# A change to a kernel

A Trainium2 kernel in raw Bass. Each change is traced through the code before it is run; then its result is given, and at the end why.

## The inputs

From the reference program:

~~~python
kernel_name = 'mk_xattn_ffn_d2_seqx_r8_6c1c96'
~~~

The reference program's inputs, by name, type and shape:

~~~text
x: float32 [4, 256, 512]
ctx_4096: float32 [4, 1601, 512]
L0_xattn_wq: float32 [512, 512]
L0_xattn_wk: float32 [128, 512]
L0_xattn_wv: float32 [128, 512]
L0_xattn_wo: float32 [512, 512]
L0_xattn_ln_w: float32 [512]
L0_ffn_A_w: float32 [512, 512]
L0_ffn_B_w: float32 [512, 512]
L0_ffn_Wq_w: float32 [16, 512]
L0_ffn_keys: float32 [64, 16]
L1_xattn_Wq: float32 [1536, 512]
L1_xattn_Wk: float32 [384, 512]
L1_xattn_Wv: float32 [384, 512]
L1_xattn_Wo: float32 [512, 1536]
L1_ffn_rmsnorm_weight: float32 [512]
L1_ffn_Wg: float32 [1376, 512]
L1_ffn_Wu: float32 [1376, 512]
L1_ffn_Wd: float32 [512, 1376]
~~~

## The kernel

This version passes the check below. Parts that the changes do not touch are left out, as marked.

~~~python
from contextlib import ExitStack
import numpy as np
import concourse.bass as bass
from concourse import mybir
F32 = mybir.dt.float32
F16 = mybir.dt.float16
ACT = mybir.ActivationFunctionType
ALU = mybir.AluOpType
AX = mybir.AxisListType.X
P = 128
B, QL, D = 4, 256, 512
CTX = 1601
DC = D // P
TOK = B * QL
# ... lines 15 to 23 left out
class Layer:
    def __init__(self, heads, kv, hd, latents_are_keys, parts, scales):
        self.H, self.G, self.HD = heads, kv, hd
        self.R = heads // kv
# ... lines 28 to 34 left out
        self.sq, self.sk, self.sv, self.so = scales
        self.stacked = parts == 1
# ... lines 37 to 42 left out
def wait(eng, sem, value):
    if not (isinstance(value, int) and value <= 0):
        eng.wait_ge(sem, value)
def chunks(n, step):
    return [(a, min(step, n - a)) for a in range(0, n, step)]
def split_items(src, dst, scale):
    _, _, nchunk, width = dst.shape
    per = max(m for m in range(1, nchunk + 1) if nchunk % m == 0 and m * width <= CTX)
    return [(src.rearrange("(c p) n -> p c n", p=P)[:, c:c + per, :], dst[:, 0, c:c + per, :],
             dst[:, 1, c:c + per, :], scale, per, width) for c in range(0, nchunk, per)]
def attention(nc, L, x_sb, id32, id16, ctxT, wqkv, wo, ln_w, tag, x_in=None, own=(), later=()):
    G, R, T, CO, VW, HD = L.G, L.R, L.T, L.CO, L.VW, L.HD
# ... lines 55 to 59 left out
    RQ = R * QL
# ... lines 61 to 63 left out
    lift = float(np.log(BOOST) * HD ** 0.5) if BOOST else 0.0
# ... lines 65 to 68 left out
    if L.stacked:
        first = tokens + queries + sum(keys, [])
    else:
        first = sum(keys[1:], []) + tokens + keys[0] + queries
# ... lines 73 to 76 left out
    by_act = [k in "TKQVA" for k, _ in groups]
    by_dve = [k in "TKQAO" or (k == "V" and not L.stacked) for k, _ in groups]
    NA, ND, NG = sum(by_act), sum(by_dve), len(groups)
    early = NKQP - 2 if L.stacked else NKQP + 2
    opening, done = [("P", i) for i in range(early)], 0
    for i in range(early, len(first)):
        opening.append(("P", i))
        upto = cdiv(JOBS * (i - early + 1), len(first) - early)
        opening += [("M", k) for k in range(done, upto)]
        done = upto
# ... lines 87 to 126 left out
    sb = lambda name, shape, dt: ctx.enter_context(nc.sbuf_tensor(f"{tag}_{name}", shape, dt))
    sem = lambda name: ctx.enter_context(nc.semaphore(f"{tag}_{name}"))
    with ctx:
        wqT, wkT, wvT = wqkv
        woT = sb("woT", [P, 2, CO, D], F16)
        stage = sb("stage", [P, 2, CTX], F32)
        hT = sb("hT", [P, 2, DC, S_KEY], F16)
        q_raw = sb("q", [P, G, (1 if L.stacked else 2) * RQ], F16)
        q_tile = q_raw[:, :, :].rearrange("p g (s n) -> p s g n", n=RQ)
        if L.stacked:
            k_tile = sb("k", [P, 1, G, L.NK], F16)
            k_flat = sb("k_flat", [P, 2, L.NK], F16)
            q_flat = sb("q_flat", [P, 2, L.NQ, QL], F16)
            v_all = sb("v", [P, T, G, VW], F32)
# ... lines 141 to 145 left out
        else:
            k_raw = sb("k", [P, 2, G * L.NK], F16)
            k_tile = k_raw[:, :, :].rearrange("p s (g n) -> p s g n", g=G)
            v_all = sb("v", [P, 2, T, G, VW], F16)
            p32 = sb("p32", [P, 2, BANK], F32)
            p_buf = sb("p", [P, 2, 2, RQ], F16)
            attn_g = q_raw[:, :, :].bitcast(F32)[:, :, 0:QT * R * HD].rearrange("p g (j n) -> p g j n", j=QT)
            aT_raw = k_raw[:, 1, 0:2 * CO * QL]
            per_g = R * HD // P
# ... lines 155 to 163 left out
        std = sb("std", [P, QT], F32)
        rstd = sb("rstd", [P, QT], F32)
        mpart = sb("mpart", [P, R * QT, NC], F32)
        negm = sb("negm", [P, R * QT], F32)
        mm = sb("mm", [P, R * QT, 2], F16)
        rec = sb("rec", [P, R * QT], F32)
        psum = ctx.enter_context(nc.psum_tensor(f"{tag}_ps", [P, 8, BANK], F32))
        oT = psum[:, 4:5, :] if L.stacked else psum[:, 3:5, :]
# ... lines 172 to 182 stand in the diff
        s_std = sem("std_ready")
        s_xn = sem("xn_ready")
        s_pg = sem("product")
        s_ga = sem("act_took")
        s_gd = sem("dve_took")
        s_kq = sem("kq_placed")
        s_kd, s_qd = sem("k_in_dram"), sem("q_in_dram")
        s_vg = sem("v_placed")
# ... lines 191 to 193 left out
        s_sh = sem("shift_turned")
        s_shc = sem("shift_placed")
        s_st = sem("st")
        s_exp = sem("exp")
        s_plo = sem("p_lo")
        s_pv = sem("pv")
        s_half = sem("oT_half")
        s_otc = [sem(f"oT_taken{k}") for k in range(2)]
# ... lines 202 to 215 stand in the diff
        def shaped(ap, m):
            return ap.rearrange("p (c n) -> p c n", c=1) if len(ap.shape) == 2 else ap
        NKQ = 16 * 3 * (1 + L.NQ) if L.stacked else 0
        last_of = {k: max(i for i, g in enumerate(groups) if g[0] == k) + 1 for k in "KQ"}
        if L.stacked:
            k_dram = nc.dram_tensor(f"{tag}_k_parts", (2, P, L.NK), F16, kind="Internal").ap()
            q_dram = nc.dram_tensor(f"{tag}_q_parts", (2, P, L.NQ * QL), F16, kind="Internal").ap()
        def pieces(kind, at, bank):
            if kind == "K":
# ... lines 225 to 229 left out
                return [(bank[0:HD, 0:KCH[n][1]], [k_tile[0:HD, s, m, cols] for s in range(2)]),
                        (bank[HD:P, 0:KCH[n][1]], [k_tile[part:part + P - HD, s, 3, cols] for s in range(2)])]
# ... lines 232 to 235 left out
            for u in range(qper):
                g, m = divmod(qper * at + u, 3)
                part = 32 * m
                src = bank[:, u * QL:(u + 1) * QL]
                out += [(src[0:HD, :], [q_tile[0:HD, s, g, m * QL:(m + 1) * QL] for s in range(2)]),
                        (src[HD:P, :], [q_tile[part:part + P - HD, s, g, 3 * QL:4 * QL] for s in range(2)])]
            return out
        def run_phases(eng, phase):
            phase(0, 0, plan[0], True, True)
            if LOOP:
                with eng.Fori(0, LOOP) as i:
                    phase(2 * i + 1, 1, plan[1], True, False)
                    phase(2 * i + 2, 0, plan[2], True, False)
            for g in range(1 + 2 * LOOP, G):
# ... lines 250 to 256 stand in the diff
            def load_x(n):
                if x_in is not None:
                    t0, t1 = (QT, TT) if n else (0, QT)
# ... lines 260 to 275 stand in the diff
                sp.wait_ge(s_gd, b * ND + sum(by_dve[:last_of["Q"]]))
                for part in range(2):
# ... lines 278 to 284 stand in the diff
                        sp.dma_start(q_tile[s * HD:(s + 1) * HD, 0, :, m * QL:(m + 1) * QL],
                                     q_dram[part][:, m * QL:(m + 1) * QL].rearrange("(g d) q -> d g q", d=HD)
                                     ).then_inc(s_kq, 16)
                sp.wait_ge(s_gd, b * ND + sum(by_dve[:last_of["K"]]))
                for part in range(2):
                    sp.dma_start(k_dram[part], k_flat[:, part, :]).then_inc(s_kd, 16)
                sp.wait_ge(s_kd, (b + 1) * 32)
                for s, part in enumerate((0, 0, 1)):
                    sp.dma_start(k_tile[s * HD:(s + 1) * HD, 0, :, :],
                                 k_dram[part].rearrange("(g d) n -> d g n", d=HD)).then_inc(s_kq, 16)
            if L.stacked:
                place_kq(0, False)
            with sp.Fori(1, B) as b:
                for c in range(DC):
                    sp.wait_ge(s_ctx, b * DC + c - 1)
                    sp.dma_start(stage[:, c % 2, :], ctxT[b, c * P:(c + 1) * P, :]).then_inc(s_w[c % 2], 16)
                if L.stacked:
                    place_kq(b, True)
            for i, (src, _, _, _, m, width) in enumerate(later):
                sp.wait_ge(s_ctx, B * DC + i - 1)
                sp.dma_start(stage_of(i, m, width), src).then_inc(s_w[i % 2], 16)
        @block.gpsimd
        def _(pool):
            sets = [(one[:, :], 1.0)]
# ... lines 309 to 315 stand in the diff
            for n, (ap, value) in enumerate(sets):
                wait(pool, s_const, n)
                if value is None:
                    pool.affine_select(out=ap[:, :], in_=ap[:, :], compare_op=ALU.not_equal, fill=1.0, base=0,
                                       pattern=[[-1, P]], channel_multiplier=1).then_inc(s_const, 1)
                else:
# ... lines 322 to 344 stand in the diff
                act.wait_ge(s_var, count)
                act.activation(std[:, :], var[:, :], ACT.Sqrt).then_inc(s_std, 1)
            root(1)
            for i, (_, hi, _, scale, m, width) in enumerate(items):
                act.wait_ge(s_w[i % 2], 16 * (i // 2 + 1))
                act.activation(shaped(hi, m), stage_of(i, m, width), ACT.Copy, scale=scale).then_inc(s_hi, 1)
            with act.Fori(0, B) as b:
                def take(i):
                    kind, at = groups[i]
                    bank = psum[:, i % NP, :]
                    act.wait_ge(s_pg, b * NG + i + 1)
                    if kind == "T":
                        act.activation(hT[:, 0, :, at * P:(at + 1) * P],
                                       bank.rearrange("p (c n) -> p c n", c=DC), ACT.Copy).then_inc(s_ga, 1)
                    elif kind in "KQ":
                        for src, dst in pieces(kind, at, bank):
                            ins = act.activation(dst[0], src, ACT.Copy, scale=1.0 / (L.sk if kind == "K" else L.sq))
                        ins.then_inc(s_ga, 1)
                    elif kind == "V":
                        if at == 0:
                            act.wait_ge(s_const, NVC)
                        n = L.rows(at)
                        dst = v_all[0:n, at, :, 0:HD] if L.stacked else v_all[0:n, 0, at, :, 0:HD]
                        act.activation(dst, bank[0:n, 0:L.KV].rearrange("p (g d) -> p g d", g=G),
                                       ACT.Copy, scale=1.0 / L.sv).then_inc(s_ga, 1)
                    elif kind == "A":
# ... lines 371 to 376 left out
                def place_shift(turns, g):
                    for kind, dh, k, bank, _ in turns:
                        if kind == "S":
                            act.wait_ge(s_sh, 2 * (b * G + g + dh) + k + 1)
                            act.activation(q_tile[SHIFT:KR, 0, g + dh, k * BANK:(k + 1) * BANK],
                                           mx[SHIFT:KR, bank, :], ACT.Copy).then_inc(s_shc, 1)
                def place_v(g, par):
                    act.activation(v_g[:, par, :, :], v_all[:, :, g, :], ACT.Copy).then_inc(s_vg, 1)
                def phase(g, par, turns, more, start):
                    for t in range(T):
# ... lines 387 to 391 left out
                        for h in range(2):
                            act.wait_ge(s_st, 2 * e + h + 1)
                            src = psum[0:n, score_bank(par, t, h), :]
                            cols = slice(h * BANK, (h + 1) * BANK)
                            if L.stacked:
                                act.activation(p_buf[0:n, buf, cols], src, ACT.Exp,
                                               scale=float(HD) ** -0.5).then_inc(s_exp, 1)
                            else:
                                if not (start and t == 0):
                                    act.wait_ge(s_plo, 2 * e + h - 1)
                                act.activation(p32[0:n, h, :], src, ACT.Exp, scale=float(HD) ** -0.5)
                                act.activation(p_buf[0:n, buf, 0, cols], src, ACT.Exp,
                                               scale=float(HD) ** -0.5).then_inc(s_exp, 1)
                        if more and t == 4 and L.stacked:
                            place_v(g + 1, 1 - par)
                        place_shift(turns[t], g)
                    if L.stacked:
                        act.wait_ge(s_pv, b * (G * T) + g * T + T)
                        dst, src = scratch[:, 0:QL], oT[:, 0, 0:QL]
                    else:
# ... lines 412 to 417 stand in the diff
                    place_v(0, 0)
                run_phases(act, phase)
                for i in range(len(first), NG):
                    if by_act[i]:
                        take(i)
                root(b + 2)
        NSTEPS = QT + 1 + (QT if lnw is not None else 0)
        STEPS = NSTEPS + G * 4
        @block.vector
        def _(dve):
# ... lines 428 to 433 left out
            def variances(batch, b):
# ... lines 435 to 440 left out
                if lnw is None:
                    dve.tensor_scalar(var[:, :], mv[:, :, 1], LN_EPS, None, ALU.add).then_inc(s_var, 1)
                else:
                    dve.tensor_scalar(var[:, :], mv[:, :, 1], 1.0 + RMS_EPS, RMS_EPS * LN_EPS, ALU.mult,
                                      ALU.add).then_inc(s_var, 1)
            def normalise(batch, b, count):
# ... lines 447 to 449 left out
                for j in range(QT):
                    ins = dve.tensor_scalar(xn[:, j, :], x_sb[:, batch * QT + j, :], mv[:, j, 0:1], rstd[:, j:j + 1],
                                            ALU.subtract, ALU.mult)
# ... lines 453 to 455 left out
                        after(ins)
                if lnw is not None:
                    settle(b)
                    for j in range(QT):
                        dve.tensor_tensor(xn[:, j, :], xn[:, j, :], lnw[:, :], ALU.mult).then_inc(s_xn, 1)
            if x_in is not None:
                dve.wait_ge(s_x[0], 16)
            variances(0, 0)
# ... lines 464 to 475 stand in the diff
                    kind, at = groups[i]
                    bank = psum[:, i % NP, :]
                    if kind == "O":
                        dve.wait_ge(s_pg, b * NG + i + 1)
                        dve.scalar_tensor_tensor(x_sb[:, b * QT + at, :], bank, 1.0 / L.so,
                                                 x_sb[:, b * QT + at, :], ALU.mult, ALU.add).then_inc(s_gd, 1)
                        return
                    dve.wait_ge(s_ga, b * NA + sum(by_act[:i + 1]))
                    if kind == "T":
                        src, scale = bank.rearrange("p (c n) -> p c n", c=DC), 1.0
                        hi, lo = (hT[:, s, :, at * P:(at + 1) * P] for s in range(2))
                    elif kind in "KQ":
                        for src, (hi, lo) in pieces(kind, at, bank):
                            ins = dve.scalar_tensor_tensor(lo, src, 1.0 / (L.sk if kind == "K" else L.sq), hi,
                                                           ALU.mult, ALU.subtract)
                        ins.then_inc(s_gd, 1)
                        return
                    elif kind == "V":
                        n = L.rows(at)
                        src, scale = bank[0:n, 0:L.KV].rearrange("p (g d) -> p g d", g=G), 1.0 / L.sv
                        hi, lo = (v_all[0:n, s, at, :, 0:HD] for s in range(2))
                    else:
                        j, n = at
                        src, scale = bank.rearrange("p (c n) -> p c n", c=4), 1.0
                        hi, lo = (aT[:, s, 4 * n:4 * n + 4, j * P:(j + 1) * P] for s in range(2))
                    dve.scalar_tensor_tensor(lo, src, scale, hi, ALU.mult, ALU.subtract).then_inc(s_gd, 1)
# ... lines 502 to 506 left out
                def shift(g, base, k):
# ... lines 508 to 510 left out
                    dve.tensor_scalar(mm[:, :, 0], negm[:, :], lift, None, ALU.add).then_inc(s_step, 1)
                    dve.wait_ge(s_step, base + k + 2)
                    dve.scalar_tensor_tensor(mm[:, :, 1], negm[:, :], lift, mm[:, :, 0], ALU.add,
                                             ALU.subtract).then_inc(s_m, 1)
                def norm(turns, g, base):
# ... lines 516 to 518 left out
                    for kind, dh, k, bank, _ in turns:
# ... lines 520 to 522 left out
                        width = P // R if L.stacked else VW
                        o.append(mx[:, bank, 0:4 * width].rearrange("p (m n) -> p m n", m=4))
                        dve.reciprocal(rec[:, 4 * k:4 * k + 4].rearrange("p (m o) -> p m o", o=1),
                                       o[k][:, :, HD:HD + 1]).then_inc(s_step, 1)
                        head = g + dh
                    dve.wait_ge(s_step, base + 2)
                    for k in range(2):
                        rk = rec[:, 4 * k:4 * k + 4]
                        if L.stacked:
                            dst = attn[:, k, bass.ds(head * (R * HD), R * HD)].rearrange("p (r d) -> p r d", r=R)
                            src = o[k][:, :, 0:HD]
                            by = rk.rearrange("p (m o) -> p m o", o=1).to_broadcast([P, R, HD])
                        else:
                            dst = attn_g[:, head, :, 2 * k * HD:(2 * k + 2) * HD].rearrange("p j (r d) -> p r j d", r=2)
                            src = o[k][:, :, 0:HD].rearrange("p (r j) d -> p r j d", r=2)
                            by = rk.rearrange("p (r j o) -> p r j o", r=2, o=1).to_broadcast([P, 2, QT, HD])
                        dve.tensor_tensor(dst, src, by, ALU.mult).then_inc(s_norm, 1)
                follows = (b + 1) & (B - 1)
                for what, i in opening:
# ... lines 542 to 547 left out
                    elif by_dve[i]:
                        take(i)
                before = b * STEPS + step[0]
                shift(0, before, 0)
                step[0] += 4 * G
                def phase(g, par, turns, more, start):
                    here = before + 2 + g * 4 - (0 if start else 2)
                    for t in range(T):
                        if not L.stacked:
                            n, buf = L.rows(t), (par + t) % 2
                            for h in range(2):
                                dve.wait_ge(s_exp, 2 * (b * (G * T) + g * T + t) + h + 1)
                                cols = slice(h * BANK, (h + 1) * BANK)
                                dve.tensor_tensor(p_buf[0:n, buf, 1, cols], p32[0:n, h, :],
                                                  p_buf[0:n, buf, 0, cols], ALU.subtract).then_inc(s_plo, 1)
                        if more and t == TS:
                            shift(g + 1, here, 0 if start else 2)
                        for kind, dh, k, bank, _ in turns[t]:
                            if kind == "M":
                                maximum(g + dh, k, bank)
                            elif kind == "O" and k == 0:
# ... lines 569 to 573 left out
                norm(closing_turns, G - 1, before + 2 + (G - 1) * 4)
# ... lines 575 to 581 left out
        def _(pe):
            PASSES = ((0, 0), (0, 1), (1, 0))
            wait(pe, s_const, NID)
            with pe.Fori(0, B) as b:
                def product(i):
                    kind, at = groups[i]
                    bank = psum[:, i % NP, :]
                    if i >= NP:
                        if by_dve[i - NP]:
                            pe.wait_ge(s_gd, b * ND + sum(by_dve[:i - NP + 1]))
                        else:
                            pe.wait_ge(s_ga, b * NA + sum(by_act[:i - NP + 1]))
                    if kind == "K" and (i == 0 or groups[i - 1][0] != "K"):
                        pe.wait_ge(s_ctx, b * DC + DC)
                    if kind == "T":
                        pe.wait_ge(s_xn, b * QT + at + 1)
                        for c in range(DC):
# ... lines 599 to 605 stand in the diff
                            m, n = at
                            a, ln = KCH[n]
                            for o, (c, wp, xp) in enumerate(ops):
                                ins = pe.matmul(bank[:, 0:ln], wkT[:, wp, c, m * P:(m + 1) * P],
                                                hT[:, xp, c, L.K0 + a:L.K0 + a + ln],
                                                start=o == 0, stop=o == len(ops) - 1)
                        elif kind == "Q":
                            for u in range(qper):
                                m = at * qper + u
                                for o, (c, wp, xp) in enumerate(ops):
# ... lines 616 to 618 left out
                        else:
                            n = L.rows(at)
                            for o, (c, wp, xp) in enumerate(ops):
                                ins = pe.matmul(bank[0:n, 0:L.KV], hT[:, xp, c, L.K0 + at * P:L.K0 + at * P + n],
                                                wvT[:, wp, c, :], start=o == 0, stop=o == len(ops) - 1)
                    elif kind == "A":
                        j, n = at
                        for c in range(4):
# ... lines 627 to 633 stand in the diff
                            for wp, xp in PASSES:
                                ins = pe.matmul(bank, aT[:, xp, c, at * P:(at + 1) * P], woT[:, wp, c, :],
                                                start=o == 0, stop=o == 3 * CO - 1)
                                o += 1
                    ins.then_inc(s_pg, 1)
                def take_turn(turn, g, begun=True):
                    kind, dh, k, bank, last = turn
                    h = g + dh
                    if last is not None:
# ... lines 643 to 645 left out
                        elif kind0 == "S":
# ... lines 647 to 649 left out
                    if kind == "M":
                        m, n = chunk_of(h if begun else None, k)
                        a, ln = KCH[n]
                        if L.stacked and not begun:
                            qm, km = q_flat[0:HD, 0, m // QT, m % QT * P:(m % QT + 1) * P], k_flat[0:HD, 0, a:a + ln]
                        else:
                            qm, km = q_tile[0:SHIFT, 0, h, m * P:(m + 1) * P], k_tile[0:SHIFT, 0, h, a:a + ln]
                        pe.matmul(mx[:, bank, 0:ln], qm, km, start=True, stop=True).then_inc(s_mx, 1)
                    elif kind == "S":
# ... lines 659 to 674 left out
                def score_T(g, t, par, start):
# ... lines 676 to 680 left out
                    for h in range(2):
                        if not (start and 2 * t + h < NST):
                            pe.wait_ge(s_exp, 2 * e + h + 1 - NST)
                        for o, (kp, qp) in enumerate(passes):
                            kr = KR if o == 0 else HD
                            ins = pe.matmul(psum[0:n, score_bank(par, t, h), :], k_tile[0:kr, kp, g, t * P:t * P + n],
                                            q_tile[0:kr, qp, g, h * BANK:(h + 1) * BANK],
                                            start=o == 0, stop=o == len(passes) - 1)
                        ins.then_inc(s_st, 1)
                def p_v(g, t, par, start):
# ... lines 691 to 703 left out
                    else:
                        pe.wait_ge(s_plo, 2 * e + 2)
                        for h in range(2):
# ... lines 707 to 710 left out
                            for o, (vp, pp) in enumerate(((1, 0), (0, 0), (0, 1))):
                                ins = pe.matmul(oT[0:VW, h, :], v_all[0:n, vp, t, g, :],
# ... lines 713 to 715 left out
                for what, i in opening:
# ... lines 717 to 719 left out
                    if L.stacked:
                        if i % (R * QT) == 0:
                            n = groups.index(("K", (0, i // (R * QT))))
                            pe.wait_ge(s_ga, b * NA + sum(by_act[:n + 1]))
                    elif i == 0:
                        pe.wait_ge(s_const, NCONST)
                        pe.wait_ge(s_gd, b * ND + sum(by_dve[:NKQP]))
# ... lines 727 to 729 left out
                pe.wait_ge(s_ga, b * NA + sum(by_act[:len(first)]))
                pe.wait_ge(s_gd, b * ND + sum(by_dve[:len(first)]))
                pe.wait_ge(s_const, NCONST)
# ... lines 733 to 735 left out
                def phase(g, par, turns, more, start):
                    for t in range(T):
                        if t + 1 < T:
                            score_T(g, t + 1, par, start)
                        elif more:
# ... lines 741 to 751 left out
def routed_ffn(nc, x_sb, ident32, wA, wB, wR, keysT, tag):
# ... lines 753 to 755 left out
    SW = 64.0
    NEG = -3.0e38
    ctx = ExitStack()
    sb = lambda name, shape, dt: ctx.enter_context(nc.sbuf_tensor(f"{tag}_{name}", shape, dt))
    sem = lambda name: ctx.enter_context(nc.semaphore(f"{tag}_{name}"))
    with ctx:
        wr32 = sb("wr32", [P, DC, RD], F32)
        wa32 = sb("wa32", [P, DC, NB], F32)
        wb32 = sb("wb32", [P, NBC, D], F32)
        keys = sb("keys", [RD, E], F32)
        wr = sb("wr", [P, 2, DC, RD], F16)
        wa = sb("wa", [P, 2, DC, NB], F16)
        wb = sb("wb", [P, 2, NBC, D], F16)
        xn = sb("xn", [P, TT, D], F32)
        xT = sb("xT", [P, 2, DC, TOK], F16)
# ... lines 771 to 780 left out
        psum = ctx.enter_context(nc.psum_tensor(f"{tag}_ps", [P, 8, BANK], F32))
# ... lines 782 to 785 left out
        s_hi, s_lo = sem("hi"), sem("lo")
# ... lines 787 to 797 left out
        def _(sp):
            for n, (dst, src) in enumerate(((wr32, wR), (wa32, wA), (wb32, wB))):
                sp.dma_start(dst[:, :, :], src.rearrange("(c p) n -> p c n", p=P)).then_inc(s_in[n], 16)
            sp.dma_start(keys[:, :], keysT).then_inc(s_in[3], 16)
        @block.scalar
        def _(act):
            def high(n):
                act.wait_ge(s_in[n], 16)
                act.activation(pairs[n][1][:, 0, :, :], pairs[n][0][:, :, :], ACT.Copy, scale=SW).then_inc(s_hi, 1)
# ... lines 807 to 815 left out
            for n in range(TOK // BANK):
                act.wait_ge(s_q, n + 1)
                act.activation(qT[:, n * BANK:(n + 1) * BANK], psum[0:RD, QB + n, :], ACT.Copy,
                               scale=1.0 / SW).then_inc(s_qc, 1)
# ... lines 820 to 826 left out
        def _(dve):
            def low(n):
                dve.wait_ge(s_hi, n + 1)
                dve.scalar_tensor_tensor(pairs[n][1][:, 1, :, :], pairs[n][0][:, :, :], SW, pairs[n][1][:, 0, :, :],
                                         ALU.mult, ALU.subtract).then_inc(s_lo, 1)
# ... lines 832 to 837 left out
            dve.tensor_scalar(var[:, :], mv[:, :, 1], LN_EPS, None, ALU.add).then_inc(s_var, 1)
# ... lines 839 to 841 left out
            for i in range(TT):
                dve.tensor_scalar(xn[:, i, :], x_sb[:, i, :], mv[:, i, 0:1], rstd[:, i:i + 1], ALU.subtract,
                                  ALU.mult).then_inc(s_xn, 1)
            low(0)
            for i in range(TT):
                dve.wait_ge(s_xhi, i + 1)
                dve.tensor_tensor(xT[:, 1, :, i * P:(i + 1) * P], blocks(i % NXB), xT[:, 0, :, i * P:(i + 1) * P],
                                  ALU.subtract).then_inc(s_xlo, 1)
# ... lines 850 to 857 left out
            dve.tensor_tensor(diff[:, :, :], sc[:, :, :], top[:, :, 0, 0:1].to_broadcast([P, TT, E]),
                              ALU.subtract).then_inc(s_diff, 1)
# ... lines 860 to 871 left out
            dve.tensor_tensor(gm[:, :, :], ex[:, :, :], mask[:, :, :], ALU.mult)
            dve.drain()
            dve.tensor_reduce(total[:, :], gm[:, :, :], AX, ALU.add)
# ... lines 875 to 877 left out
            dve.scalar_tensor_tensor(gate[:, :, :], gm[:, :, :], SCALING / SW,
                                     inv[:, :].rearrange("p (t o) -> p t o", o=1).to_broadcast([P, TT, E]), ALU.mult,
                                     ALU.mult)
            dve.drain()
            def gated(i):
                dve.wait_ge(s_z, i + 1)
                gi = gate[:, bass.ds(i, 1), :].rearrange("p t e -> p (t e)").rearrange("p (e o) -> p e o", o=1)
                dve.tensor_tensor(zg[:, :, :], psum[:, ZB, :].rearrange("p (e r) -> p e r", r=RANK),
                                  gi.to_broadcast([P, E, RANK]), ALU.mult).then_inc(s_zg, 1)
            def z_low(i):
                dve.wait_ge(s_zhi, i + 1)
                dve.tensor_tensor(zT[:, 1, :, :], blocks(ZTB), zT[:, 0, :, :], ALU.subtract).then_inc(s_zlo, 1)
            def result(i):
                dve.wait_ge(s_y, i + 1)
                dve.scalar_tensor_tensor(x_sb[:, i, :], psum[:, YB, :], 1.0 / SW, x_sb[:, i, :], ALU.mult,
                                         ALU.add).then_inc(s_x, 1)
# ... lines 894 to 907 left out
        def _(pe):
            ops = [(c, wp, xp) for c in range(DC) for wp, xp in ((0, 0), (0, 1), (1, 0))]
            for i in range(TT):
                pe.wait_ge(s_xn, i + 1)
                wait(pe, s_xlo, i - NXB + 1)
                for c in range(DC):
                    ins = pe.transpose(psum[:, i % NXB, c * P:(c + 1) * P], xn[:, i, c * P:(c + 1) * P], ident32)
                ins.then_inc(s_xT, 1)
            pe.wait_ge(s_lo, 1)
            for n in range(TOK // BANK):
                pe.wait_ge(s_xlo, (n + 1) * BANK // P)
                for o, (c, wp, xp) in enumerate(ops):
# ... lines 920 to 922 left out
            def z_of(i):
                for o, (c, wp, xp) in enumerate(ops):
# ... lines 925 to 934 left out
            pe.wait_ge(s_lo, 2)
            z_of(0)
            pe.wait_ge(s_lo, 3)
# ... lines 938 to 943 left out
            def result(i):
                pe.wait_ge(s_zlo, i + 1)
                for o, (c, wp, xp) in enumerate(ops):
# ... lines 947 to 957 left out
def int8_ffn(nc, x_sb, ident32, ident16, norm_w, Wg, Wu, Wd, out, tag):
    I = Wg.shape[0]
# ... lines 960 to 966 left out
    sb = lambda name, shape, dt: ctx.enter_context(nc.sbuf_tensor(f"{tag}_{name}", shape, dt))
    sem = lambda name: ctx.enter_context(nc.semaphore(f"{tag}_{name}"))
    with ctx:
        wgT = sb("wgT", [P, DC, I], F16)
        wuT = sb("wuT", [P, DC, I], F16)
# ... lines 972 to 975 left out
        groups, items, at = [], [], 0
        for W, dst, row in ((Wg, wgT, wsg), (Wu, wuT, wsu), (Wd, wdT, wsd)):
            width = W.shape[1]
            per = HB // cdiv(width, P) or 1
            for a, n in chunks(W.shape[0] // P, per) + [(W.shape[0] // P, 0)]:
                rows, n = (P, n) if n else (W.shape[0] - a * P, 1)
                if rows:
                    groups.append(dict(src=W[a * P:a * P + n * rows, :], dst=dst, col=a * P, rows=rows, n=n,
                                       width=width, at=at, first=len(items)))
                    items += [(row, a * P + k * P, rows) for k in range(n)]
                    at += n * width
        NG, NI, RAW = len(groups), len(items), at
        turns = [(g, a, m) for g, G in enumerate(groups) for a, m in chunks(cdiv(G["width"], P), HB // G["n"])]
        last_turn = [max(k for k, t in enumerate(turns) if t[0] == g) for g in range(NG)]
        spans = []
        for n, (row, col, rows) in enumerate(items):
# ... lines 992 to 998 left out
        wmax = sb("wmax", [P, NI], F32)
        wscale = sb("wscale", [P, NI], F32)
        winv = sb("winv", [P, NI], F32)
# ... lines 1002 to 1008 left out
        xqT = sb("xqT", [P, TT, DC, P], F16)
# ... lines 1010 to 1017 left out
        psum = ctx.enter_context(nc.psum_tensor(f"{tag}_ps", [P, 8, BANK], F32))
# ... lines 1019 to 1033 left out
        XTN = HB // DC
# ... lines 1035 to 1037 left out
        def raw_group(g):
            G = groups[g]
            return raw[0:G["rows"], G["at"]:G["at"] + G["n"] * G["width"]]
        def quant_group(g):
            G = groups[g]
            return quant[0:G["rows"], g % 3, 0:G["n"] * G["width"]]
# ... lines 1044 to 1052 left out
        def _(sp):
            sp.dma_start(nw[:, :], norm_w.partition_broadcast(P)).then_inc(s_nw, 16)
            for g, G in enumerate(groups):
                sp.dma_start(raw_group(g).rearrange("p (t n) -> p t n", t=G["n"]),
                             G["src"].rearrange("(t p) n -> p t n", t=G["n"])).then_inc(s_raw[g], 16)
            with sp.Fori(0, TT) as i:
                sp.wait_ge(s_x, i + 1)
                sp.dma_start(out[bass.ds(i * P, P), :], x_sb[:, i, :]).then_inc(s_out, 16)
            sp.wait_ge(s_out, 16 * TT)
        @block.gpsimd
        def _(pool):
# ... lines 1064 to 1069 left out
            for g, G in enumerate(groups):
                rows = G["rows"]
                pool.wait_ge(s_winv, g + 1)
                for n in range(G["first"], G["first"] + G["n"]):
                    wait(pool, s_scaled, n - 3)
                    pool.tensor_scalar(diag[0:rows, n % 4, 0:rows], ident32[0:rows, 0:rows],
                                       wscale[0:rows, n:n + 1], None, ALU.mult).then_inc(s_diag, 1)
            def multiply(i, par):
                pool.wait_ge(s_silu, i + 1)
                pool.wait_ge(s_up, i + 1)
                pool.tensor_tensor(hid[:, par, :], gate[:, par, :], up[:, par, :], ALU.mult).then_inc(s_hid, 1)
# ... lines 1081 to 1085 left out
        def _(act):
# ... lines 1087 to 1096 left out
            def place_row(s):
                row, col, n, _ = spans[s]
# ... lines 1099 to 1101 left out
            for g, G in enumerate(groups):
                act.wait_ge(s_winv, g + 1)
                for n in range(G["n"]):
                    part = raw[0:G["rows"], G["at"] + n * G["width"]:G["at"] + (n + 1) * G["width"]]
                    ins = act.activation(part, part, ACT.Copy, bias=ROUND,
                                         scale=winv[0:G["rows"], G["first"] + n:G["first"] + n + 1])
# ... lines 1108 to 1114 left out
                if g == XROUND:
                    act.wait_ge(s_xratio, 1)
                    for i in range(TT):
                        ins = act.activation(y[:, i, :], y[:, i, :], ACT.Copy, bias=ROUND, scale=xratio[:, i:i + 1])
                    ins.then_inc(s_xround, 1)
                if XCLIP + 1 < g <= XCLIP + 1 + NXT:
                    n = g - XCLIP - 2
                    act.wait_ge(s_xT, n + 1)
                    act.activation(xqT[:, n * XTN:(n + 1) * XTN, :, :],
                                   half(XT + n % 2)[:, :].rearrange("p (t c n) -> p t c n", t=XTN, c=DC),
# ... lines 1125 to 1129 left out
            def silu(i, par):
                act.wait_ge(s_gate, i + 1)
                act.activation(gate[:, par, :], gate[:, par, :], ACT.Silu, scale=column(xs, i)).then_inc(s_silu, 1)
            def rounding(k, par):
                act.wait_ge(s_hratio, k + 1)
                act.activation(hid[:, par, :], hid[:, par, :], ACT.Copy, bias=ROUND,
                               scale=column(hratio, k)).then_inc(s_hround, 1)
# ... lines 1137 to 1158 left out
        def _(dve):
# ... lines 1160 to 1164 left out
            def weight_scale(g):
# ... lines 1166 to 1170 left out
                step(dve.tensor_scalar(wscale[0:G["rows"], at], wmax[0:G["rows"], at], 1.0 / QMAX, FLOOR, ALU.mult,
                                       ALU.max))
                dve.reciprocal(winv[0:G["rows"], at], wscale[0:G["rows"], at]).then_inc(s_winv, 1)
            def weight_clip(g):
# ... lines 1175 to 1177 left out
                step(dve.tensor_scalar(quant_group(g), raw_group(g), ROUND, QMAX, ALU.subtract, ALU.min))
# ... lines 1179 to 1185 left out
            dve.tensor_scalar(var[:, :], mv[:, :, 1], 1.0 + EPS, EPS * LN_EPS, ALU.mult, ALU.add).then_inc(s_var, 1)
# ... lines 1187 to 1189 left out
            for g in range(NG):
                weight_scale(g)
                if g < TT // 2:
                    for i in (2 * g, 2 * g + 1):
                        step(dve.scalar_tensor_tensor(y[:, i, :], x_sb[:, i, :], mv[:, i, 0:1], nw[:, :],
                                                      ALU.subtract, ALU.mult))
                        step(dve.tensor_reduce(ymax[:, i:i + 1], y[:, i, :], AX, ALU.max,
                                               apply_absolute_value=True))
                if g == TT // 2:
                    step(dve.tensor_tensor(yn[:, :], ymax[:, :], norm[:, :], ALU.mult))
                    step(dve.tensor_scalar(xs[:, :], yn[:, :], 1.0 / QMAX, FLOOR, ALU.mult, ALU.max))
                    step(dve.reciprocal(xinv[:, :], xs[:, :]))
                    dve.tensor_tensor(xratio[:, :], xinv[:, :], norm[:, :], ALU.mult).then_inc(s_xratio, 1)
                    step(dve.tensor_scalar(xs127[:, :], xs[:, :], 1.0 / QMAX, None, ALU.mult))
                if g == XCLIP:
                    dve.wait_ge(s_xround, 1)
                    step(dve.tensor_scalar(xq[:, :, :], y, ROUND, QMAX, ALU.subtract, ALU.min))
# ... lines 1207 to 1213 left out
            def gate_of(i, par):
                dve.wait_ge(s_g, i + 1)
                dve.tensor_tensor(gate[:, par, :], psum[:, 0:UP, :].rearrange("p a n -> p (a n)")[:, 0:I], wsg[:, :],
                                  ALU.mult).then_inc(s_gate, 1)
            def up_of(i, par):
                dve.wait_ge(s_u, i + 1)
                dve.tensor_tensor(up[:, par, :], psum[:, UP:UP + 3, :].rearrange("p a n -> p (a n)")[:, 0:I],
                                  wsu[:, :], ALU.mult).then_inc(s_up, 1)
            def scale_of(k, par, base=0):
# ... lines 1223 to 1225 left out
                step(dve.tensor_scalar(at(hs), at(hmax), at(xs127), FLOOR, ALU.mult, ALU.max), base)
                step(dve.reciprocal(at(hinv), at(hs)), base)
                dve.tensor_scalar(at(hratio), at(hinv), at(xs), None, ALU.mult).then_inc(s_hratio, 1)
            def clip_of(k, par, base=0):
                dve.wait_ge(s_hround, k + 1)
                step(dve.tensor_scalar(hq[:, par, 0:I], hid[:, par, :], ROUND, QMAX, ALU.subtract, ALU.min), base)
                dve.tensor_scalar(hq[:, par, 0:I], hq[:, par, 0:I], -QMAX, None, ALU.max).then_inc(s_hq, 1)
            def result_of(k, base=0):
                dve.wait_ge(s_y, k + 1)
                step(dve.scalar_tensor_tensor(res[:, :], psum[:, Y, :], column(hs, k), wsd[:, :], ALU.mult, ALU.mult), base)
                dve.tensor_tensor(x_sb[:, k, :], res[:, :], x_sb[:, k, :], ALU.add).then_inc(s_x, 1)
            def tile(i, par):
                before, steps[0] = steps[0], before_loop
# ... lines 1239 to 1246 left out
                steps[0] = before + DSTEPS * (TT - 2) // 2
# ... lines 1248 to 1260 left out
        def _(pe):
            pe.wait_ge(s_ones, NMS)
            k = 0
            for g, G in enumerate(groups):
                if XCLIP < g <= XCLIP + NXT:
                    n = g - XCLIP - 1
                    pe.wait_ge(s_xq, 1)
                    wait(pe, s_xTc, n - 1)
                    for t in range(XTN):
                        for c in range(DC):
                            at = (t * DC + c) * P
# ... lines 1272 to 1274 left out
                rows, wide = G["rows"], G["width"]
                pe.wait_ge(s_wq, g + 1)
                while k < len(turns) and turns[k][0] == g:
                    a, m = turns[k][1:]
                    wait(pe, s_placed, k - NTURN + 1)
                    for c in range(m):
                        for n in range(G["n"]):
                            at, src = (c * G["n"] + n) * P, n * wide + (a + c) * P
                            ins = pe.transpose(half(TURN + k % NTURN)[:, at:at + rows],
                                               quant[0:rows, g % 3, src:src + P], ident16[0:rows, 0:rows])
                    ins.then_inc(s_turned, 1)
                    k += 1
                for n in range(G["first"], G["first"] + G["n"]):
                    s = next(s for s in range(NS) if n in spans[s][3])
                    if n == spans[s][3][0]:
                        wait(pe, s_placed_row, s - NSCALE + 1)
                    at = items[n][1] - spans[s][1]
# ... lines 1292 to 1297 left out
            def product(i, weights, bank, done):
                for n, (a, m) in enumerate(ICH):
                    for c in range(DC):
                        ins = pe.matmul(psum[:, bank + n, 0:m], xqT[:, i, c, :], weights[:, c, a:a + m],
                                        start=c == 0, stop=c == DC - 1)
                ins.then_inc(done, 1)
# ... lines 1304 to 1327 left out
            def head():
                for i in range(2):
                    wait(pe, s_gate, i)
                    product(i, wgT, 0, s_g)
                    wait(pe, s_up, i)
# ... lines 1333 to 1340 left out
def build(nc, a, out, upto=4, start=0):
    with ExitStack() as ctx:
# ... lines 1343 to 1346 left out
        if start in (1, 3):
            import numpy
            s_pre = ctx.enter_context(nc.semaphore("pre"))
            with nc.Block() as block:
                @block.sync
                def _(sp):
                    sp.dma_start(x_sb[:, :, :], a["x"].rearrange("(t p) n -> p t n", p=P)).then_inc(s_pre, 16)
                    sp.dma_start(id32[:, :], a["dev_id32"]).then_inc(s_pre, 16)
                    sp.dma_start(id16[:, :], a["dev_id16"]).then_inc(s_pre, 16)
                    sp.wait_ge(s_pre, 48)
        L0 = Layer(32, 8, 16, False, 1, (16.0, 16.0, 64.0, 64.0))
        L1 = Layer(16, 4, 96, True, 3, (16.0, 16.0, 64.0, 64.0))
        def projections(L, tag, names, stack):
            tiles = [stack.enter_context(nc.sbuf_tensor(f"{tag}_{n}T", [P, 2, DC, w], F16))
                     for n, w in (("wq", L.DO), ("wk", L.KV), ("wv", L.KV))]
            loads = [split_items(a[n], t, s) for n, t, s in zip(names, tiles, (L.sq, L.sk, L.sv))]
            return tiles, loads
        with ExitStack() as inner:
            w1, loads1 = projections(L1, "a1", ("wq1", "wk1", "wv1"), inner)
            with ExitStack() as own:
                w0, loads0 = projections(L0, "a0", ("wq0", "wk0", "wv0"), own)
                if upto >= 1 > start:
                    attention(nc, L0, x_sb, id32, id16, a["ctxT"], w0, a["wo0"], a["ln_w"], "a0", x_in=a["x"],
                              own=loads0, later=[it for w in loads1 for it in w])
# ... lines 1371 to 1378 left out
        else:
            s_dbg = ctx.enter_context(nc.semaphore("dbg"))
            with nc.Block() as block:
                @block.sync
                def _(sp):
                    sp.dma_start(out.rearrange("(t p) n -> p t n", p=P), x_sb[:, :, :]).then_inc(s_dbg, 16)
                    sp.wait_ge(s_dbg, 16)
# ... lines 1386 to 1412 left out
~~~

## The check

Each version is built for the chip and then run in the instruction-level simulator with its race detector on. The run must end, and the outputs must be finite and agree with the reference within bounds. A version can fail by a data race, a semaphore race, a deadlock, NaN or inf, wrong values, a read of memory that it has not written, or a refusal by the build. The simulator fills memory that was never written with NaN and refuses most reads of bytes that still belong to an earlier tile. The race detector takes semaphore waits and drains, with what follows from them, as order. Queue order serves between TensorE's matmuls and transposes, except in the row-tile case below; on another engine it does not order a compute instruction's write after an earlier compute instruction's read, whatever the distance. It also counts as data races, when nothing orders them, two engines on one PSUM bank and 32-partition quadrant, reads included; two matmuls from different row tiles of one tiling mode into one bank and quadrant; and two Pool instructions in which different Q7 cores both read or both write the same 16 partitions, the cores being counted from each operand's start partition. A wait on an engine's compute instruction covers its earlier compute instructions. Most reads of SBUF or PSUM bytes last written under another tensor's name are refused, padding included.

## Change 1, to the kernel above

~~~diff
--- before.py
+++ after.py
@@ -172,11 +172,11 @@
         mx = psum[:, NP:8, :]
         s_w = [sem(f"loaded{i}") for i in range(2)]
         s_x = [sem("x_first"), sem("x_rest")]
-        s_zero = sem("zeros")
         s_lnw = sem("lnw_in")
         s_const = sem("const")
         s_hi = sem("hi")
         s_lo = sem("lo")
+        s_wo = sem("wo_split")
         s_ctx = sem("context")
         s_pool = sem("pool_step")
         s_var = sem("var_ready")
@@ -202,14 +202,13 @@
         s_tr = sem("o_turned")
         s_norm = sem("o_normed")
         s_step = sem("dve_step")
-        items = [it for w in (own if L.stacked else own[1:]) for it in w]
+        items = [it for w in own for it in w]
+        NW = len(items)
         items += [(ctxT[0, c * P:(c + 1) * P, :], hT[:, 0, c, QL:S_KEY], hT[:, 1, c, QL:S_KEY], 1.0, 1, CTX)
                   for c in range(DC)]
-        is_ctx = [False] * (len(items) - DC) + [True] * DC
-        rest = [it for w in (() if L.stacked else own[:1]) for it in w] + split_items(wo, woT, L.so)
-        items += rest
-        is_ctx += [False] * len(rest)
-        NI, NW = len(items), len(items) - DC
+        wo_items = split_items(wo, woT, L.so)
+        NWO = len(wo_items)
+        NI = NW + DC + NWO
         assert NI % 2 == 0 and len(later) % 2 == 0
         def stage_of(i, m, width):
             return stage[:, i % 2, 0:m * width].rearrange("p (c n) -> p c n", c=m)
@@ -250,7 +249,7 @@
                 phase(g, g % 2, plan[g], g < G - 1, False)
         NID = 5 if x_in is not None else 0
         NVC = max(NID, 1) + 2
-        NCONST = NVC + (2 if L.stacked else 1)
+        NCONST = NVC + (3 if L.stacked else 1)
         block = ctx.enter_context(nc.Block())
         @block.sync
         def _(sp):
@@ -260,16 +259,19 @@
                     sp.dma_start(x_sb[:, t0:t1, :],
                                  x_in[t0 * P:t1 * P, :].rearrange("(t p) n -> p t n", p=P)).then_inc(s_x[n], 16)
             load_x(0)
-            for i, (src, _, _, _, m, width) in enumerate(items):
-                if i >= 2:
-                    sp.wait_ge(s_ctx if is_ctx[i - 2] else s_lo,
-                               sum(1 for c in is_ctx[:i - 1] if c == is_ctx[i - 2]))
+            for i, (src, _, _, _, m, width) in enumerate(items + wo_items):
+                if i >= NW + DC + 2:
+                    sp.wait_ge(s_wo, i - 1 - NW - DC)
+                elif i >= NW + 2:
+                    sp.wait_ge(s_ctx, i - 1 - NW)
+                elif i >= 2:
+                    sp.wait_ge(s_lo, i - 1)
                 sp.dma_start(stage_of(i, m, width), shaped(src, m)).then_inc(s_w[i % 2], 16)
                 if i == 1 and lnw is not None:
                     sp.dma_start(lnw[:, :], ln_w.partition_broadcast(P)).then_inc(s_lnw, 16)
-                if i == NI - len(rest) - 1:
+                if i == NW + DC - 1:
                     load_x(1)
-            sp.wait_ge(s_lo, NW)
+            sp.wait_ge(s_wo, NWO)
             def place_kq(b, again):
                 if again:
                     sp.wait_ge(s_kq, b * NKQ)
@@ -278,7 +280,6 @@
                     sp.dma_start(q_dram[part], q_flat[:, part, :, :].rearrange("p m q -> p (m q)")).then_inc(s_qd, 16)
                 if not again:
                     sp.wait_ge(s_const, NCONST)
-                    sp.wait_ge(s_zero, 1)
                 sp.wait_ge(s_qd, (b + 1) * 32)
                 for s, part in enumerate((0, 1, 0)):
                     for m in range(L.NQ):
@@ -309,7 +310,8 @@
             if x_in is not None:
                 sets += [(id32[:, :], 0.0), (id16[:, :], 0.0), (id32, None), (id16, None)]
             if L.stacked:
-                sets += [(v_all[:, :, :, :], 0.0), (v_all[:, :, :, HD:HD + 1], 1.0), (k_tile[:, 0, :, :], 0.0)]
+                sets += [(v_all[:, :, :, :], 0.0), (v_all[:, :, :, HD:HD + 1], 1.0), (k_tile[:, 0, :, :], 0.0),
+                         (q_tile[:, 0, :, :], 0.0)]
             else:
                 sets += [(v_all[:, 0, :, :, HD:HD + 1], 1.0), (v_all[:, 1, :, :, HD:HD + 1], 0.0)]
             sets.append((k_tile[SHIFT:KR, 0, :, :], 1.0))
@@ -322,23 +324,28 @@
                     pool.memset(ap, value).then_inc(s_const, 1)
             assert len(sets) == NCONST
             pool.wait_ge(s_const, NCONST)
+            def split(i, item, before, done):
+                _, hi, lo, scale, m, width = item
+                pool.wait_ge(s_w[i % 2], 16 * (i // 2 + 1))
+                pool.tensor_scalar(hi, stage_of(i, m, width), scale, 0.0, ALU.mult, ALU.add).then_inc(s_pool, 1)
+                pool.wait_ge(s_pool, before + 1)
+                pool.tensor_scalar(stage_of(i, m, width), stage_of(i, m, width), scale, 0.0, ALU.mult,
+                                   ALU.add).then_inc(s_pool, 1)
+                pool.wait_ge(s_pool, before + 2)
+                pool.tensor_tensor(lo, stage_of(i, m, width), hi, ALU.subtract).then_inc(done, 1)
+            for n, item in enumerate(wo_items):
+                split(NW + DC + n, item, 2 * n, s_wo)
             with pool.Fori(1, B) as b:
                 for c in range(DC):
                     pool.wait_ge(s_w[c % 2], 16 * (NI // 2 + c // 2 + 1) + (b - 1) * (16 * (DC // 2)))
                     pool.wait_ge(s_pg, (b - 1) * NG + len(first))
                     pool.tensor_tensor(hT[:, 0, c, QL:S_KEY], stage[:, c % 2, :],
                                        one[:, :].to_broadcast([P, CTX]), ALU.mult).then_inc(s_pool, 1)
-                    pool.wait_ge(s_pool, (b - 1) * DC + c + 1)
+                    pool.wait_ge(s_pool, 2 * NWO + (b - 1) * DC + c + 1)
                     pool.tensor_tensor(hT[:, 1, c, QL:S_KEY], stage[:, c % 2, :], hT[:, 0, c, QL:S_KEY],
                                        ALU.subtract).then_inc(s_ctx, 1)
-            for i, (_, hi, lo, scale, m, width) in enumerate(later):
-                pool.wait_ge(s_w[i % 2], 16 * (NI // 2 + (B - 1) * DC // 2 + i // 2 + 1))
-                pool.tensor_scalar(hi, stage_of(i, m, width), scale, 0.0, ALU.mult, ALU.add).then_inc(s_pool, 1)
-                pool.wait_ge(s_pool, (B - 1) * DC + 2 * i + 1)
-                pool.tensor_scalar(stage_of(i, m, width), stage_of(i, m, width), scale, 0.0, ALU.mult,
-                                   ALU.add).then_inc(s_pool, 1)
-                pool.wait_ge(s_pool, (B - 1) * DC + 2 * i + 2)
-                pool.tensor_tensor(lo, stage_of(i, m, width), hi, ALU.subtract).then_inc(s_ctx, 1)
+            for n, item in enumerate(later):
+                split(NI + (B - 1) * DC + n, item, 2 * NWO + (B - 1) * DC + 2 * n, s_ctx)
         @block.scalar
         def _(act):
             def root(count):
@@ -412,6 +419,7 @@
                         act.wait_ge(s_half, b * G + g + 1)
                         dst, src = scratch[0:VW, 0:BANK], oT[0:VW, 0, :]
                     act.activation(dst, src, ACT.Copy).then_inc(s_otc[0], 1)
+                act.wait_ge(s_const, NCONST)
                 place_shift(opening_turns, 0)
                 if L.stacked:
                     act.wait_ge(s_ga, b * NA + sum(by_act[:len(first)]))
@@ -464,12 +472,10 @@
             if lnw is not None:
                 dve.wait_ge(s_lnw, 16)
             normalise(0, 0, 1)
-            if L.stacked:
-                dve.memset(q_tile[:, 0, :, :], 0.0).then_inc(s_zero, 1)
             for i, (_, hi, lo, scale, m, width) in enumerate(items):
                 dve.wait_ge(s_hi, i + 1)
                 dve.scalar_tensor_tensor(shaped(lo, m), stage_of(i, m, width), scale, shaped(hi, m), ALU.mult,
-                                         ALU.subtract).then_inc(s_ctx if is_ctx[i] else s_lo, 1)
+                                         ALU.subtract).then_inc(s_lo if i < NW else s_ctx, 1)
             with dve.Fori(0, B) as b:
                 step[0] = NSTEPS
                 def take(i):
@@ -599,7 +605,7 @@
                             ins = pe.transpose(bank[:, c * P:(c + 1) * P], xn[:, at, c * P:(c + 1) * P], id32[:, :])
                     elif kind in "KQV":
                         if groups[i - 1][0] == "T":
-                            pe.wait_ge(s_lo, len(own[0]) if L.stacked else NW)
+                            wait(pe, s_lo, len(own[0]) if L.stacked else NW)
                             pe.wait_ge(s_gd, b * ND + sum(by_dve[:i]))
                         ops = [(c, wp, xp) for c in range(DC) for wp, xp in PASSES]
                         if kind == "K":
@@ -627,7 +633,7 @@
                             ins = pe.transpose(bank[:, c * P:(c + 1) * P], attn_block(j, 4 * n + c), id32[:, :])
                     else:
                         if at == 0:
-                            pe.wait_ge(s_lo, NW)
+                            pe.wait_ge(s_wo, NWO)
                             pe.wait_ge(s_gd, b * ND + sum(by_dve[:NG - QT]))
                         o = 0
                         for c in range(CO):
~~~

### Trace

1. Hunks in order.
 - Semaphores: `s_zero` goes, `s_wo` comes.
 - Items: `items` holds all of `own`, then the context chunks; `wo_items` is separate; `NW`, `NWO` and `NI` are recomputed.
 - `NCONST` for the stacked layer is `NVC + 3`.
 - SP: one loop over `items + wo_items` with a three-way release wait; the closing wait is on `s_wo`; the `s_zero` wait is removed.
 - Pool sets: the `q_tile` zero fill is added.
 - Pool: a `split` helper handles `wo_items` and `later`; `s_pool` offsets gain `2 * NWO`.
 - ScalarE: `act.wait_ge(s_const, NCONST)` is added before `place_shift(opening_turns, 0)`.
 - VectorE: the memset is removed; the increment is `s_lo if i < NW else s_ctx`.
 - PE: `wait(pe, s_lo, ...)` before Q/K/V, and `s_wo` before the O products.

2. Which layer is which. `Layer(32, 8, 16, False, 1, ...)` gives `stacked = parts == 1`, so L0 is stacked, with `own=loads0` and `x_in` set. L1 is not stacked; its call is left out. Its weights come through L0's `later`, so `own` is probably `()`.

3. Item counts. For L0, the wq tile has width 512, and m must divide 4 with 512m <= 1601, so per = 2 and there are 2 items. Widths 128 for wk and wv give per = 4, one item each, so NW = 4. With DO = 512, CO = 4 and NWO = 2, NI = 4 + 4 + 2 = 10. For L1 with empty `own`, CO = 12, per = 3, NWO = 4 and NI = 8. `later` has 4 + 1 + 1 = 6. Both asserted parities hold.

4. Does each stage load wait for the right release? L0, i = 2: `s_lo >= 1`, item 0 freed. i = 5: `s_lo >= 4`, item 3. i = 6: `i >= NW + 2`, `s_ctx >= 1`, item 4, the first context chunk. i = 9: `s_ctx >= 4`, item 7. The `s_wo` branch starts at i = 10, past L0's end. L1: i = 2 gives `s_ctx >= 1`; i = 6 gives `s_wo >= 1`, the first wo item in slot 0; i = 7 gives `s_wo >= 2`. With NW = 0 the `s_lo` branch is never reached. VectorE's increment follows `dve.wait_ge(s_hi, i + 1)`, so ScalarE's read of the slot is covered too.

5. Does anything overwrite the last two wo slots? `sp.wait_ge(s_wo, NWO)` precedes both `place_kq` and the batch loop. `s_wo` is incremented by the final `tensor_tensor`, and the wait covers Pool's earlier in-place stage write. The loop's first load uses slot 0, agreeing with even NI. No overwrite is possible.

6. Pool split in numbers. L0, n = 0: i = 8, slot 0, waits `s_w[0] >= 80`; items 0, 2, 4, 6, 8 make five loads, so 80 is exact. hi raises `s_pool` to 1, the wait is 1; the in-place scaling raises it to 2, the wait is 2; then lo. n = 1 uses 3 and 4. The batch loop at b = 1, c = 0 waits `4 + 0 + 0 + 1 = 5`; its last trip (b = 3, c = 3) waits 16. `later` n = 0 has before = 4 + 12 = 16 and waits 17 and 18. Its load index is 10 + 12 = 22, slot 0, threshold 16 * 12 = 192; the former formula 16 * (5 + 6 + 0 + 1) agrees. n = 5 has index 27, slot 1, threshold 224, which is the 14th load there. Each Pool dependence has a completion wait, which the Trainium skill requires between different Q7 cores.

7. Are the Pool operands legal? `woT[:, 0, c:c+per, :]` is [P, per, 512] F16, and `stage_of` gives [P, per, 512] F32, in SBUF throughout. These are the operations already applied to `later`, with both inputs starting at partition 0. Nothing touches PSUM.

8. Can `s_ctx` be met by the wrong incrementer? VectorE gives increments 1 to 4, Pool the rest. Pool's first waits `s_pg >= len(first)`, and the first K product in that list waits `s_ctx >= DC`, so VectorE's four precede it. `s_wo` and `s_lo` have one incrementing engine each.

9. The constants. L0: `one`, two zeros and two identities make 5; v zero and v ones make 7 = NVC; k zero, q zero, k ones make 10 = NVC + 3. L1: 1 + 2 + 1 = 4 = 3 + 1. `wait(pool, s_const, n)` puts the k ones after the k zeros even across Q7 cores, and V's `NVC` threshold still names the v fills.

10. Who can touch `q_tile` before its new fill finishes? SP's placement DMAs follow `sp.wait_ge(s_const, NCONST)` on the first batch. ScalarE writes `q_tile[SHIFT:KR]` in `place_shift`, and the added wait stands directly before the first call. PE's phase reads follow `pe.wait_ge(s_const, NCONST)`; its opening maxima in the stacked layer read `q_flat`. The fill has the same tensor name and extent as the removed memset, so the padding rows between the stacked parts and SHIFT are still zeroed.

11. Could a cycle form? Pool's fills wait only on Pool. Its wo splits wait on loads, which wait on `s_lo` and `s_ctx` from VectorE, fed by ScalarE's `s_hi`; in L1 the loads i = 6 and i = 7 wait instead on `s_wo` from Pool's splits of the first two wo items, whose loads are issued earlier. Those item loops come ahead of the batch loops and need only the loads. SP reaches its closing `s_wo` wait after issuing every wo load. ScalarE's added wait depends only on the fills. Nothing closes a cycle.

12. Do the PE waits still cover the weights? In L0 queries follow tokens, so `s_lo >= len(own[0]) = 2` covers wq. K waits `s_ctx >= 4`, and VectorE's context increments come after all four weight items, so wk and wv are covered before later V products. In L1 `wait` skips the value 0, the weights having been split in L0's block; `s_ctx` and `s_gd` cover hT. The O products read `woT`, written only by Pool: `pe.wait_ge(s_wo, NWO)` covers hi and lo.

13. The removed VectorE memset incremented only `s_zero`, not `s_step`, so the step counts stand. Left-out lines cannot be checked for leftover uses of the removed names.

14. Weighing: no fault was found. The riskiest new access is Pool's zero fill of `q_tile` against ScalarE's shift write and SP's DMAs, closed by `act.wait_ge(s_const, NCONST)` and SP's matching wait. Next is the reuse of stage after wo, closed by `sp.wait_ge(s_wo, NWO)`. The arithmetic is the same hi/lo split, so values should stay in bounds. The forecast is a pass.

Verdict before the run: it passes the check (chance of passing: 90 in 100).

### Result

The version passed the check.

## Why change 1 passed

A near version failed with a data race:

~~~text
RaceCondition: Single-core race (core 0)
WRITE(a0_q) without proper synchronization with prior op WRITE(a0_q) which is Pool instruction #14, but this WRITE is only synchronized with Pool instructions through #12.
Prior Instruction I-207 :  PL Memset wait:S[a0_const]>=8 out=[dt.float16@a0_q_set:[[8192, 128], [1, 8192]]] mode=Const constant=0  update:S[a0_const]++1
Current Instruction I-427 : ACT Activation wait:S[a0_shift_turned]>=R[Activation_tmp_424] out=[dt.float16@a0_q_set+786432:[[8192, 2], [1, 512]]] in=[dt.float32@a0_ps_set+396800:[[4096, 2], [1, 512]], 0, 1, 0] func=ActivationFunctionType.Copy  update:S[a0_shift_placed]++1
~~~

From that version to this one:

~~~diff
--- before.py
+++ after.py
@@ -420,4 +420,5 @@
                         dst, src = scratch[0:VW, 0:BANK], oT[0:VW, 0, :]
                     act.activation(dst, src, ACT.Copy).then_inc(s_otc[0], 1)
+                act.wait_ge(s_const, NCONST)
                 place_shift(opening_turns, 0)
                 if L.stacked:
~~~

The easiest break was moving the `q_tile` zero fill from VectorE to Pool. The fill covers all 128 partitions, and ScalarE later writes shift rows `q_tile[SHIFT:KR]` inside it. If the fill came second, it would wipe those rows.

The near version lacked `act.wait_ge(s_const, NCONST)` and raced exactly there. Pool's Memset, constant 0 on `a0_q_set`, waits `S[a0_const]>=8`. It is therefore set 8 counted from 0, the new entry `(q_tile[:, 0, :, :], 0.0)`. The colliding Activation starts at 786432, which is 96 rows of 8192, and covers two rows: the `place_shift` copy. ScalarE was ordered only through Pool instruction #12, two before #14. That is likely the v ones, reached by `act.wait_ge(s_const, NVC)` with NVC = 7.

The rule comes from the check and the message: two engines' writes to the same bytes need a semaphore path. ScalarE's wait on `s_sh` (`a0_shift_turned` in the message), whose increment stands in left-out lines, gave no path that covers that fill.

Here the added line waits for 10, after all ten sets, and stands before `place_shift(opening_turns, 0)`. SP's DMAs into `q_tile` keep `sp.wait_ge(s_const, NCONST)`, now covering the fill that `s_zero` covered. No chip run is shown.

The trace in hindsight. Step 10 decided it, naming ScalarE's shift write against Pool's fill and the added wait; step 14 ranked that pair first. Recounted: NI = 4 + 4 + 2 = 10 and 0 + 4 + 4 = 8; Pool thresholds 80, 5, 16, 192 and 224; constants 10 and 4. Step 2 guessed that L1's `own` is `()`, and steps 3, 4 and 12 use it. Step 10's opening maxima on `q_flat` depend on a call in left-out lines. The pass settles, for the simulator, step 13's doubt about leftover uses of removed names.

To carry over. When an initialising fill moves to another engine, list every other engine that reads or writes those bytes and find, for each, a wait that covers the fill's new place in its sequence, since a wait for an earlier constant does not.
